# A change to a kernel

A Trainium2 kernel in raw Bass. Each change is traced through the code before it is run; then its result is given, and at the end why.

## The inputs

From the reference program:

~~~python
kernel_name = 'mk_gnn_preln_d4_gnn_r8_f17e12'
~~~

The reference program's inputs, by name, type and shape:

~~~text
x: float32 [256, 768]
src: int32 [4352]
dst: int32 [4352]
edge_type_3: int32 [4352]
edge_type_4: int32 [4352]
L0_gnn_query_embs: float32 [8, 64, 768]
L0_gnn_W_rel1: float32 [3, 768, 768]
L0_gnn_W_root1: float32 [768, 768]
L0_gnn_b1: float32 [768]
L0_gnn_W_rel2: float32 [3, 768, 768]
L0_gnn_W_root2: float32 [768, 768]
L0_gnn_b2: float32 [768]
L0_gnn_Wg: float32 [768, 1536]
L0_gnn_bg: float32 [768]
L0_gnn_Wq: float32 [768, 1536]
L0_gnn_bq: float32 [768]
L1_gnn_W1: float32 [4, 768, 768]
L1_gnn_root1: float32 [768, 768]
L1_gnn_b1: float32 [768]
L1_gnn_W2: float32 [4, 768, 768]
L1_gnn_root2: float32 [768, 768]
L1_gnn_b2: float32 [768]
L1_gnn_W3: float32 [4, 768, 768]
L1_gnn_root3: float32 [768, 768]
L1_gnn_b3: float32 [768]
L2_gnn_W1: float32 [768, 256]
L2_gnn_a_src1: float32 [4, 64]
L2_gnn_a_dst1: float32 [4, 64]
L2_gnn_b1: float32 [256]
L2_gnn_W2: float32 [256, 256]
L2_gnn_a_src2: float32 [1, 256]
L2_gnn_a_dst2: float32 [1, 256]
L2_gnn_b2: float32 [256]
L2_gnn_Wm1: float32 [256, 256]
L2_gnn_bm1: float32 [256]
L2_gnn_Wm2: float32 [256, 768]
L2_gnn_bm2: float32 [768]
L3_gnn_W1: float32 [768, 768]
L3_gnn_a_src1: float32 [8, 96]
L3_gnn_a_dst1: float32 [8, 96]
L3_gnn_b1: float32 [768]
L3_gnn_W2: float32 [768, 768]
L3_gnn_a_src2: float32 [1, 768]
L3_gnn_a_dst2: float32 [1, 768]
L3_gnn_b2: float32 [768]
~~~

## The kernel

This version passes the check below. Parts that the changes do not touch are left out, as marked.

~~~python
from contextlib import ExitStack
import concourse.bass as bass
from concourse import mybir
P = 128
N = 256
NT = N // P
F = 768
KC = F // P
FH = F // 2
E = 4352
EC = E // P
B, L = 8, 64
NB = N // B
LH = L // 2
R3, R4 = 3, 4
# ... lines 16 to 18 left out
ZU = 2
FOLDED = [s % 5 in (1, 3) for s in range(KC * B)]
STEPS = KC * B
NU = 33
NEG = -1.0e30
EPS = 1e-5
SLOPE = 0.2
F32, F32R, BF16 = mybir.dt.float32, mybir.dt.float32r, mybir.dt.bfloat16
I32, I16 = mybir.dt.int32, mybir.dt.int16
# ... lines 28 to 33 stand in the diff
GB_M1, GB_M2 = 512, 2304
PROJ = [(6, 256, 0, 30), (2, 256, 1536, 30), (2, 256, 2048, 30), (2, 768, 2560, 30), (6, 768, 0, 31), (6, 768, 0, 32)]
PTILE = [0, 3, 4, 5, 6, 9, 12]
class Chain:
    def __init__(self, eng, sem):
        self.eng, self.sem, self.n = eng, sem, 0
    def step(self, ins):
        self.n += 1
        ins.then_inc(self.sem, 1)
        self.eng.wait_ge(self.sem, self.n)
def build(nc, x, ei, qT, consts, brows, gbias, gavec, W, out):
    ctx = ExitStack()
    with ctx:
        at = [nc.sbuf_base]
        def place(size):
            o = (at[0] + 31) // 32 * 32
            at[0] = o + size
            return o
        def sb(name, shape, dt, off=None):
            size = 1
            for s in shape[1:]:
                size *= s
            size *= {F32: 4, F32R: 4, I32: 4, BF16: 2, I16: 2}[dt]
            o = place(size) if off is None else off
            return nc.alloc_sbuf_tensor_at(name, shape, dt, offset=o)
        def sem(name):
            return ctx.enter_context(nc.semaphore(name))
        ps = ctx.enter_context(nc.psum_tensor("ps", [P, 8, 512], F32))
        Wr = sb("w_raw", [P, 3, 2 * F], F32)
        Wh = sb("w_hi", [P, 3, 2 * F], F32R)
        Wl = sb("w_lo", [P, 3, 2 * F], F32R)
        y_off = place(12288)
        YTh = sb("yt_hi", [P, 2, KC, N], F32R, y_off)
        YTl = sb("yt_lo", [P, 2, KC, N], F32R)
        H = sb("h", [P, NT, F], F32)
        t_off = place(6144)
# ... lines 70 to 76 stand in the diff
        SELn = sb("sel_node", [P, 2, 1024], F32R)
        SELl = sb("sel_query", [P, 2, 512], F32R)
        selb = sb("sel_row", [P, SELK, P], F32R)
# ... lines 80 to 117 stand in the diff
        blkS = sb("blk_s", [8, 2048], F32, g_off)
        blkM = sb("blk_m", [8, 2048], F32, g_off + 8192)
        blkD = sb("blk_d", [8, 2048], F32, g_off + 16384)
        gout = sb("g_out", [P, NT, F], F32, y_off + 6144)
        elu_t = sb("elu_t", [P, NT, F], F32, g_off)
        s_const, s_edge, s_x, s_q, s_bias = (sem(n) for n in ("s_const", "s_edge", "s_x", "s_q", "s_bias"))
        s_raw = [sem(f"s_raw{j}") for j in range(3)]
        s_whi, s_wlo, s_used = sem("s_whi"), sem("s_wlo"), sem("s_used")
        s_cst = sem("s_cst")
        s_chain = sem("s_chain")
        s_achain = sem("s_achain")
        s_pchain = sem("s_pchain")
        s_var, s_rstd, s_norm = sem("s_var"), sem("s_rstd"), sem("s_norm")
        s_H, s_hhi, s_h = sem("s_H"), sem("s_hhi"), sem("s_h")
# ... lines 132 to 138 stand in the diff
        s_gate1, s_gate2 = sem("s_gate1"), sem("s_gate2")
        s_z, s_sig, s_mul, s_add, s_red = sem("s_z"), sem("s_sig"), sem("s_mul"), sem("s_add"), sem("s_red")
        s_qihi, s_qilo, s_tr, s_tanh, s_alpha = (sem(n) for n in ("s_qihi", "s_qilo", "s_tr", "s_tanh", "s_alpha"))
        s_x2, s_res, s_gv = sem("s_x2"), sem("s_res"), sem("s_gv")
        s_cntT, s_cnt = sem("s_cntT"), sem("s_cnt")
        p_H, p_t, p_hi, p_lo, p_out, p_ev = (sem(n) for n in ("p_H", "p_t", "p_hi", "p_lo", "p_out", "p_ev"))
        g_h, g_al, g_alT, g_blkS, g_ms, g_m, g_mT, g_blk, g_bc, g_zz, g_lk, g_sub, g_rl, g_ex, g_p, g_o, g_el, g_ex2 = (
            sem(n) for n in ("g_h", "g_al", "g_alT", "g_blkS", "g_ms", "g_m", "g_mT", "g_blk", "g_bc", "g_zz",
                             "g_lk", "g_sub", "g_rl", "g_ex", "g_p", "g_o", "g_el", "g_ex2"))
        s_fin, s_store = sem("s_fin"), sem("s_store")
        block = ctx.enter_context(nc.Block())
        def nodes(ap):
            return ap.rearrange("(t p) f -> p t f", p=P)
        def two_banks(nt):
            return ps[:, 2 * nt:2 * nt + 2, 0:FH]
        def halves(ap):
            return ap.rearrange("p (h f) -> p h f", h=2)
        def tile3(j):
            return ps[:, 4 + j, :].rearrange("p (k n) -> p k n", k=2)
        def wait_out(eng, group, t, U):
            if t == 0:
                eng.wait_ge(s_out, group + 1)
            else:
                eng.wait_ge(s_used, 3 * U + 3)
        @block.sync
        def _(sp):
# ... lines 165 to 167 left out
            sp.dma_start(const_in[:], consts).then_inc(s_const, 16)
            sp.dma_start(bias_in[:], brows).then_inc(s_bias, 16)
# ... lines 170 to 176 left out
            sp.dma_start(nodes(out), X[:]).then_inc(s_store, 16)
            sp.wait_ge(s_store, 16)
        @block.gpsimd
        def _(pool):
            ch = Chain(pool, s_pchain)
            def w_lo(U):
                for j in range(3):
                    w_lo_slab(U, j)
            def w_lo_slab(U, j):
                pool.wait_ge(s_whi, 3 * U + (j + 1))
                pool.tensor_tensor(Wl[:, j, :], Wr[:, j, :], Wh[:, j, :], ALU.subtract).then_inc(s_wlo, 1)
            def rstd(n):
                pool.wait_ge(s_var, n + 1)
                pool.tensor_tensor(small[:, 48:50], small[:, 44:46], mhalf[:], ALU.pow).then_inc(s_rstd, 1)
# ... lines 191 to 205 stand in the diff
            for h in range(2):
# ... lines 207 to 214 stand in the diff
                    w_lo(7 * i + (1 + v))
                for f in range(KC):
                    for b in range(B):
                        st = f * B + b
# ... lines 219 to 222 left out
                        pool.wait_ge(s_mul, ZU * (STEPS * i + (st + 1)))
                        if st >= 2:
                            pool.wait_ge(s_red, STEPS * i + (st - 1))
                        ins = pool.tensor_tensor(S[:, st % 2, :], PR[:, st % 2, 0:1024], PR[:, st % 2, 1024:2048],
                                                 ALU.add)
                        if FOLDED[st]:
                            ins.then_inc(s_fold, 1)
                            pool.wait_ge(s_fold, sum(FOLDED) * i + sum(FOLDED[:st + 1]))
                            s3 = S[:, st % 2, :].rearrange("p (n l) -> p n l", l=LH)
# ... lines 232 to 237 stand in the diff
                    w_lo(5 * i + (16 + v))
            rstd(2)
            w_lo(31)
            rstd(3)
            w_lo(32)
        @block.scalar
        def _(act):
            ch = Chain(act, s_achain)
            def copy(o, i):
                return act.activation(o, i, ACT.Copy)
            def w_hi_slab(U, j, first=False):
                act.wait_ge(s_raw[j], 16 * U + 16)
                if not first:
                    act.wait_ge(s_used, 3 * U + (j - 2))
                copy(Wh[:, j, :], Wr[:, j, :]).then_inc(s_whi, 1)
            def w_hi(U, first=False):
                for j in range(3):
                    w_hi_slab(U, j, first)
            def yt_hi(T, slot, scaled=None):
                for j in range(3):
                    if scaled is None:
                        act.wait_ge(s_yt, T + (j + 1))
                    else:
                        act.wait_ge(s_scale, scaled + (j + 1))
                    copy(YTh[:, slot, 2 * j:2 * j + 2, :], tile3(j)).then_inc(s_ythi, 1)
            def relu_norm(n, h_sem):
                act.wait_ge(s_norm, 2 * n + 2)
                for t in range(NT):
                    act.activation(H[:, t, :], H[:, t, :], ACT.Relu).then_inc(h_sem, 1)
            def h_hi(n):
                act.wait_ge(s_H, n)
                for t in range(NT):
# ... lines 270 to 276 stand in the diff
            w_hi(0, first=True)
            relu_norm(0, s_H)
            for t in range(2):
                for u in range(NT):
# ... lines 281 to 283 left out
                        wait_out(act, 2, u, 0)
                    for g in range(2):
                        copy(halves(QG[0:64, 4 * t + 2 * u + g, :]), ps[64 * g:64 * g + 64, 2 * u:2 * u + 2, 0:FH]
# ... lines 287 to 294 stand in the diff
                    if v < 3:
                        yt_hi(None, (v + 1) % 2, 9 * i + 3 * v)
                    w_hi(7 * i + (2 + v))
                for t in range(NT):
                    wait_out(act, 3 * i + 3, t, 7 * i + 4)
                    act.activation(halves(H[:, t, :]), two_banks(t), ACT.Relu).then_inc(s_H, 1)
                yt_hi(15 * i + 12, 0)
                w_hi(7 * i + 6)
                def hg_hi(pair):
# ... lines 304 to 306 left out
                    copy(halves(HG[0:64, pair, :]), ps[r:r + 64, 2 * (pair // 2):2 * (pair // 2) + 2, 0:FH]
                         ).then_inc(s_hghi, 1)
                hg_hi(0)
                hg_hi(1)
                for f in range(KC):
                    for b in range(B):
# ... lines 313 to 322 stand in the diff
                            w_hi_slab(7 * i + 8, (f - 3) // 2)
                        if f > 0 and b == 1:
                            act.wait_ge(s_red, STEPS * i + B * f)
                            copy(YTh[:, 1, f - 1, :], qiT[:, f - 1, :]).then_inc(s_qihi, 1)
                act.wait_ge(s_red, STEPS * i + STEPS)
                copy(YTh[:, 1, KC - 1, :], qiT[:, KC - 1, :]).then_inc(s_qihi, 1)
                act.wait_ge(s_tr, i + 1)
                tflat = ps[:, 4:7, :].rearrange("p b n -> p (b n)")
                for t in range(NT):
                    act.activation(tq[:, t, :], tflat[:, t * F:(t + 1) * F], ACT.Tanh).then_inc(s_tanh, 1)
                for t in range(NT):
                    wait_out(act, 3 * i + 5, t, 7 * i + 7)
                    act.activation(halves(alpha[:, t, :]), two_banks(t), ACT.Sigmoid).then_inc(s_alpha, 1)
# ... lines 336 to 342 stand in the diff
                yt_hi(15 * i + 30, 0)
                for v in range(5):
                    if v < 4:
                        yt_hi(None, (v + 1) % 2, 12 * i + (18 + 3 * v))
                    w_hi(5 * i + (16 + v))
                for t in range(NT):
                    wait_out(act, i + 9, t, 5 * i + 19)
                    act.activation(halves(H[:, t, :]), two_banks(t), ACT.Relu).then_inc(s_H, 1)
                h_hi(2 * i + 14)
            yt_hi(60, 0)
            for v in range(5):
# ... lines 354 to 362 stand in the diff
                    act.wait_ge(p_t, PTILE[q] + j + 1)
                    copy(YTh[:, 0, 2 * j:2 * j + 2, :], tile3(j)).then_inc(p_hi, 1)
            def gat(g, q):
                hn, c, _, _, _ = GAT[g]
                hv = hau[:, 0:NT * hn * (c + 1)].rearrange("p (t h c) -> p t h c", t=NT, h=hn)
                for t in range(NT):
                    act.wait_ge(p_out, 2 * q + t + 1)
                    if hn * c == F:
                        src = two_banks(t)
                        if hn == 1:
                            dst = halves(hv[:, t, 0, 0:c])
                            copy(dst, src).then_inc(g_h, 1)
                        else:
                            for u in range(2):
                                ins = copy(hv[:, t, 4 * u:4 * u + 4, 0:c],
                                           ps[:, 2 * t + u, 0:FH].rearrange("p (h c) -> p h c", c=c))
                            ins.then_inc(g_h, 1)
                    else:
                        copy(hv[:, t, :, 0:c], ps[:, 2 * t, 0:hn * c].rearrange("p (h c) -> p h c", c=c)).then_inc(g_h, 1)
# ... lines 382 to 404 left out
        def _(pe):
# ... lines 406 to 441 left out
            def transposed(src, sem_, chunks=KC):
                for j in range(chunks // 2):
                    for kk in range(2):
                        for t in range(NT):
                            k = 2 * j + kk
                            ins = pe.transpose(ps[:, 4 + j, kk * N + t * P:kk * N + (t + 1) * P],
                                               src[:, t, k * P:(k + 1) * P], ident[:])
# ... lines 449 to 461 left out
            def count_chunk(slot, last, ready):
                pe.wait_ge(s_oh, ready)
                for t in range(NT):
                    for u in range(2):
# ... lines 466 to 494 stand in the diff
                pe.wait_ge(s_H, 4 * i + 2)
                transposed(H, s_yt)
                pe.wait_ge(s_h, 2 * i + 2)
                aggregate(A3, 0, T)
                for v in range(4):
                    last_unit[0] = v == 3
                    product(U + v, v % 2, T + 3 * v, (0, i) if v == 0 else None)
                    if v < 2:
                        aggregate(A3, v + 1, T + 3 * (v + 1))
                pe.wait_ge(s_H, 4 * i + 4)
                transposed(H, s_yt)
                for j in range(3):
                    pe.wait_ge(s_wlo, 3 * (U + 4) + (j + 1))
                    pe.wait_ge(s_ytlo, T + (12 + j + 1))
# ... lines 509 to 516 left out
                for f in range(KC):
# ... lines 518 to 520 left out
                    for b in range(B):
                        st = f * B + b
                        if f == 0:
                            pe.wait_ge(s_hglo, 4 * i + (b // 2 + 1))
                        for u in range(ZU):
                            k = ZU * st + u
                            if k >= ZU:
                                pe.wait_ge(s_mul, ZU * STEPS * i + (k - 1))
                            for rows, sel in ((HG[:, b // 2, f * P:(f + 1) * P], SELn), (QG[:, b, f * P:(f + 1) * P], SELl)):
                                for h in range(2):
# ... lines 531 to 537 stand in the diff
                            if (f, b) == (0, 4):
                                pe.wait_ge(s_hglo, 4 * i + 4)
                                bias_mm(1, i)
# ... lines 541 to 552 left out
                pe.wait_ge(s_mul, ZU * STEPS * i + ZU * STEPS)
                pe.wait_ge(s_red, STEPS * i + STEPS)
                tflat = ps[:, 4:7, :].rearrange("p b n -> p (b n)")
                for t in range(NT):
                    for f in range(KC):
                        ins = pe.transpose(tflat[:, t * F + f * P:t * F + (f + 1) * P],
                                           qiT[:, f, t * P:(t + 1) * P], ident[:])
                ins.then_inc(s_tr, 1)
                pe.wait_ge(s_wlo, 3 * (U + 6) + 3)
                pe.wait_ge(s_qilo, 6 * i + 6)
                for t in range(NT):
# ... lines 564 to 581 stand in the diff
                    last_unit[0] = v == 4
                    product(U + v, v % 2, T + 3 * v, ((3, 0) if last else (2, i)) if v == 0 else None)
                    if v < 3:
                        aggregate(A4, v + 1, T + 3 * (v + 1))
                last_unit[0] = False
# ... lines 587 to 599 stand in the diff
                if q > 0:
                    pe.wait_ge(p_lo, PTILE[q])
                transposed(H, p_t, chunks)
                cols = ((0, 0, w),) if w <= 512 else ((0, 0, FH), (1, FH, FH))
# ... lines 604 to 661 left out
            project(5)
            gat(3)
        @block.vector
# ... lines 665 to 671 stand in the diff
                ch.step(ins)
                for t in range(NT):
                    ins = dve.bn_aggr(small[:, 24 + 2 * t:26 + 2 * t],
                                      small[:, 12 * t:12 * t + 12])
# ... lines 676 to 681 stand in the diff
                                      ALU.subtract, ALU.mult).then_inc(s_norm, 1)
            def h_lo(n):
                for t in range(NT):
                    dve.wait_ge(s_hhi, n + (t + 1))
                    TT(Hl[:, t, :], H[:, t, :], Hh[:, t, :], ALU.subtract).then_inc(s_h, 1)
            def yt_lo_tile(T, slot, j):
                dve.wait_ge(s_ythi, T + (j + 1))
                TT(YTl[:, slot, 2 * j:2 * j + 2, :], tile3(j), YTh[:, slot, 2 * j:2 * j + 2, :],
                   ALU.subtract).then_inc(s_ytlo, 1)
# ... lines 691 to 701 stand in the diff
            dve.wait_ge(s_const, 16)
            dve.tensor_copy(iota[:], const_in[:, C_IOTA:C_IOTA + N])
# ... lines 704 to 707 left out
            tmp = small[:, 64:64 + EC]
            for k, col, t0 in ((2, 2, 0), (3, 3, 0), (4, 3, 2)):
                ch.step(dve.tensor_scalar(tmp, edge_i[:, col, :], float(t0 + 1), PACK, ALU.is_equal, ALU.mult))
                ch.step(dve.scalar_tensor_tensor(out=ef(k), in0=edge_i[:, col, :], scalar=float(t0), in1=tmp,
                                                 op0=ALU.is_equal, op1=ALU.add))
            def onehots(c, slot, wait):
                if wait is not None:
                    dve.wait_ge(s_adj, wait)
                col = lambda k: (edge_f[:, k, c:c + 1] if isinstance(c, int) else edge_f[:, k, bass.DynSlice(c, 1)])
                dve.tensor_scalar(OH[:, slot, :], iota[:], col(0), None, ALU.is_equal)
                for k in range(3):
# ... lines 719 to 729 stand in the diff
            TT(Bias[32:32 + BIAS_ROWS, :], bias_in[:], Bias[0:BIAS_ROWS, :], ALU.subtract).then_inc(s_brow, 1)
            for t in range(2):
# ... lines 732 to 741 stand in the diff
                                  ALU.mult, ALU.add).then_inc(s_chain, 1)
            ch.n += NT
            dve.wait_ge(s_chain, ch.n)
            ch.step(dve.tensor_scalar(other[:], other[:], ROUND, -ROUND, ALU.add, ALU.add))
            dve.tensor_scalar(A3[:, :, 1, :], other[:, :, 0:N], MID, None, ALU.add)
            for k in range(2):
                dve.tensor_scalar(A4i[:, :, 2 * k + 1, :], other[:, :, (k + 1) * N:(k + 2) * N], MID, None, ALU.add)
            for t in range(NT):
                for k in range(3):
                    lo = k * N
                    while lo < (k + 1) * N:
                        hi = min((k + 1) * N, (lo // FH + 1) * FH)
                        dst = A3[:, t, 0, lo - k * N:hi - k * N] if k == 0 else A4i[:, t, 2 * (k - 1), lo - k * N:hi - k * N]
                        ins = dve.scalar_tensor_tensor(out=dst, in0=other[:, t, lo:hi], scalar=-PACK,
                                                       in1=ps[:, 4 + 2 * t + lo // FH, lo % FH:lo % FH + hi - lo],
                                                       op0=ALU.mult, op1=ALU.add)
                        lo = hi
            ch.step(ins)
            ch.step(TT(rest[:], A4i[:, :, 0, :], A4i[:, :, 1, :], ALU.add))
# ... lines 761 to 785 stand in the diff
                    r = 64 * (pair % 2)
                    TT(halves(HG[64:128, pair, :]), ps[r:r + 64, 2 * (pair // 2):2 * (pair // 2) + 2, 0:FH],
                       halves(HG[0:64, pair, :]), ALU.subtract).then_inc(s_hglo, 1)
                hg_lo(0)
                hg_lo(1)
                def reduce(st):
                    f, b = st // B, st % B
                    dve.wait_ge(s_add, STEPS * i + (st + 1))
                    dve.tensor_reduce(qiT[:, f, b * NB:(b + 1) * NB], S[:, st % 2, :].rearrange(
                        "p (n l) -> p n l", l=LH)[:, :, 0:LH // 2 if FOLDED[st] else LH],
                                      AX.X, ALU.add).then_inc(s_red, 1)
                def qi_lo(f):
                    dve.wait_ge(s_qihi, 6 * i + (f + 1))
                    TT(YTl[:, 1, f, :], qiT[:, f, :], YTh[:, 1, f, :], ALU.subtract).then_inc(s_qilo, 1)
                for st in range(STEPS):
                    f, b = st // B, st % B
                    if st in (1, 3):
                        hg_lo(2 + st // 2)
# ... lines 804 to 810 stand in the diff
                           qTf[:, f, l0:l0 + LH].unsqueeze(1).broadcast_to([P, NB, LH]), ALU.mult).then_inc(s_mul, 1)
                    if st >= 1:
                        reduce(st - 1)
                    if f > 0 and b == 2:
                        qi_lo(f - 1)
                reduce(STEPS - 1)
                qi_lo(KC - 1)
                for t in range(NT):
                    dve.wait_ge(s_tanh, 2 * i + (t + 1))
                    TT(tq[:, t, :], tq[:, t, :], H[:, t, :], ALU.subtract).then_inc(s_gate1, 1)
                for t in range(NT):
                    dve.wait_ge(s_gate1, 2 * i + (t + 1))
                    dve.wait_ge(s_alpha, 2 * i + (t + 1))
                    TT(tq[:, t, :], tq[:, t, :], alpha[:, t, :], ALU.mult).then_inc(s_gate2, 1)
                for t in range(NT):
# ... lines 826 to 855 stand in the diff
            ch.step(dve.tensor_copy(cnt[:, 0, :, :], cnt[:, 1, :, :]))
# ... lines 857 to 871 stand in the diff
                    dve.wait_ge(p_hi, PTILE[q] + j + 1)
                    TT(YTl[:, 0, 2 * j:2 * j + 2, :], tile3(j), YTh[:, 0, 2 * j:2 * j + 2, :],
                       ALU.subtract).then_inc(p_lo, 1)
            def gat(g, self_loop):
                hn, c, o_s, o_d, o_b = GAT[g]
                hc, w = hn * c, hn * N
                hv = hau[:, 0:NT * hn * (c + 1)].rearrange("p (t h c) -> p t h c", t=NT, h=hn)
                dve.wait_ge(g_h, 2 * g + 2)
                ch.step(dve.memset(hv[:, :, :, c:c + 1], 1.0))
                for t in range(NT):
                    for k, o in ((0, o_s), (1, o_d)):
                        tv = gtmp[:, 0:hc].rearrange("p (h c) -> p h c", h=hn)
                        ch.step(TT(tv, hv[:, t, :, 0:c], av[:, o:o + hc].rearrange("p (h c) -> p h c", h=hn), ALU.mult))
                        ins = dve.tensor_reduce(small[:, 64 + 16 * t + k * hn:64 + 16 * t + k * hn + hn], tv,
                                                AX.X, ALU.add)
# ... lines 887 to 912 left out
                dve.scalar_tensor_tensor(out=mx, in0=mx, scalar=SLOPE, in1=mx, op0=ALU.mult, op1=ALU.max).then_inc(g_m, 1)
# ... lines 914 to 917 left out
                for t in range(NT):
# ... lines 919 to 927 left out
                    TT(zt.rearrange("p (b n) -> p b n", b=nb_), zt.rearrange("p (b n) -> p b n", b=nb_), pm,
                       ALU.subtract).then_inc(g_sub, 1)
                for t in range(NT):
                    z3 = zb[:, t, 0:w].rearrange("p (h n) -> p h n", h=hn)
                    dve.wait_ge(g_ex, 2 * g + t + 1)
                    TT(z3, z3, cnt[:, self_loop, t, :].unsqueeze(1).broadcast_to([P, hn, N]), ALU.mult).then_inc(g_p, 1)
                for t in range(NT):
# ... lines 935 to 940 left out
                    else:
                        per = max(1, hn // 2)
                        nbk = 1 if hn == 1 else 2
                        for u in range(nbk):
# ... lines 945 to 948 left out
                            ch.step(TT(gout[:, t, u * per * c:(u + 1) * per * c].rearrange("p (h c) -> p h c", h=per),
                                       pv[:, :, 0:c], r_.unsqueeze(2).broadcast_to([P, per, c]), ALU.mult))
                    ch.step(TT(gout[:, t, 0:hc], gout[:, t, 0:hc], gb[:, o_b:o_b + hc], ALU.add))
            def relu_to_h(hc):
                for t in range(NT):
                    dve.tensor_scalar(H[:, t, 0:hc], gout[:, t, 0:hc], 0.0, None, ALU.max).then_inc(p_H, 1)
# ... lines 955 to 961 left out
            for t in range(NT):
                dve.wait_ge(p_out, 4 + t + 1)
                ch.step(TT(gout[:, t, 0:256], ps[:, 2 * t, 0:256], gb[:, GB_M1:GB_M1 + 256], ALU.add))
            relu_to_h(256)
            proj_lo(3)
            for t in range(NT):
# ... lines 968 to 974 stand in the diff
            ch.step(dve.tensor_scalar(H[:], gout[:], 0.0, None, ALU.max))
            dve.wait_ge(g_ex2, 1)
            for t in range(NT):
                dve.scalar_tensor_tensor(out=H[:, t, :], in0=elu_t[:, t, :], scalar=-1.0, in1=H[:, t, :],
                                         op0=ALU.add, op1=ALU.add).then_inc(p_H, 1)
            proj_lo(5)
            gat(3, 1)
            for t in range(NT):
                TT(X[:, t, :], X[:, t, :], gout[:, t, :], ALU.add).then_inc(s_fin, 1)
def kernel(**inputs):
# ... lines 985 to 988 left out
    def unit(w):
        return w.reshape(KC, P, F).transpose(1, 0, 2).reshape(P, 3, 2 * F)
# ... lines 991 to 1030 left out
~~~

## The check

Each version is built for the chip and then run in the instruction-level simulator with its race detector on. The run must end, and the outputs must be finite and agree with the reference within bounds. A version can fail by a data race, a semaphore race, a deadlock, NaN or inf, wrong values, a read of memory that it has not written, or a refusal by the build. The simulator fills memory that was never written with NaN and refuses most reads of bytes that still belong to an earlier tile.

## Change 1, to the kernel above

~~~diff
--- before.py
+++ after.py
@@ -28,6 +28,7 @@
 ALU, ACT, AX = mybir.AluOpType, mybir.ActivationFunctionType, mybir.AxisListType
 C_IOTA, C_P, C_P64, C_P32 = 0, N, N + 1, N + 2
 C_ALL = N + 3
+SLOTS = 8
 SELK = 8
 BIAS_ROWS = 4
 GAT = [(4, 64, 0, 256, 0), (1, 256, 512, 768, 256), (8, 96, 1024, 1792, 768), (1, 768, 2560, 3328, 1536)]
@@ -70,7 +71,10 @@
         qiT = sb("qi_t", [P, KC, N], F32, t_off)
         A3 = sb("a3", [P, NT, R3, N], F32R)
         A4i = sb("a4_i", [P, NT, R4, N], I16)
-        rinv3 = sb("rinv3", [P, R3, N], F32)
+        deg3 = sb("deg3", [P, R3, N], I16)
+        deg4 = sb("deg4", [P, R4, N], I16)
+        rinv = sb("rinv", [P, N], F32, t_off)
+        X = sb("x", [P, NT, F], F32)
         ident = sb("ident", [P, P], F32)
         ones = sb("ones", [P, P], F32R)
         onesf = sb("ones_f", [8, P], F32)
@@ -80,38 +84,37 @@
         Bias = sb("bias", [P, 2 * F], F32R)
         q_off = place(12288)
         qTf = sb("q_t", [P, KC, B * L], F32, q_off)
-        z_off = place(38912)
+        z_off = place(36864)
         HG = sb("hg", [P, B // 2, F], F32R, z_off)
         QG = sb("qg", [P, B, F], F32R, z_off + 4 * F * B // 2)
         g_off = place(24576)
         small = sb("small", [P, 128], F32)
         mhalf = sb("mhalf", [P, NT], F32)
-        const_in = sb("const_in", [P, C_ALL], F32, z_off)
-        bias_in = sb("bias_in", [BIAS_ROWS, 2 * F], F32, z_off + 2048)
+        bias_in = sb("bias_in", [BIAS_ROWS, 2 * F], F32, z_off + 12288)
         edge_i = sb("edge_i", [P, 4, EC], I32, t_off)
         edge_f = sb("edge_f", [P, 5, EC], F32, t_off + 16 * EC)
         oh_off = (t_off + 36 * EC + 31) // 32 * 32
         iota = sb("iota", [P, N], BF16, oh_off)
-        OH = sb("onehot_src", [P, 2, N], BF16, oh_off + 512)
-        V = sb("onehot_dst", [P, 2, 3 * N], BF16, oh_off + 1536)
-        off_l = sb("offset_l", [P, P], BF16, g_off)
-        off_r = sb("offset_r", [P, FH], BF16, g_off + 256)
-        other = sb("other_count", [P, NT, 3 * N], F32, g_off + 1024)
-        rest = sb("rest_count", [P, NT, N], F32, g_off + 1024 + 6144)
+        const_in = sb("const_in", [P, C_ALL], F32, oh_off + 1536)
+        OH = sb("onehot_src", [P, SLOTS, N], BF16, g_off)
+        V = sb("onehot_dst", [P, SLOTS, 3 * N], BF16, g_off + 2 * SLOTS * N)
+        A4t = sb("a4_setup", [P, NT, R4, N], F32R, g_off + 8 * SLOTS * N)
+        off_l = sb("offset_l", [P, P], BF16, oh_off + 512)
+        off_r = sb("offset_r", [P, FH], BF16, oh_off + 768)
+        other = sb("other_count", [P, NT, 3 * N], F32, z_off)
+        rest = sb("rest_count", [P, NT, N], F32, z_off + 6144)
         Hh = sb("h_hi", [P, NT, F], F32R, g_off)
         Hl = sb("h_lo", [P, NT, F], F32R, g_off + 6144)
         PR = sb("prod", [P, 2, 2048], F32, g_off)
         S = sb("sums", [P, 2, 1024], F32, g_off + 16384)
         alpha = sb("alpha", [P, NT, F], F32, g_off + 12288)
         tq = sb("tanh_q", [P, NT, F], F32, g_off + 18432)
-        X = sb("x", [P, NT, F], F32, z_off)
-        A4 = sb("a4", [P, NT, R4, N], F32R, z_off + 6144)
-        rinv4 = sb("rinv4", [P, R4, N], F32, z_off + 6144 + 8192)
-        av = sb("a_vec", [P, 4096], F32, z_off + 6144)
-        cnt = sb("count", [P, 2, NT, N], F32, z_off + 22528)
-        neg = sb("masked", [P, 2, NT, N], F32, z_off + 26624)
-        hau = sb("h_aug", [P, 1568], F32, z_off + 30720)
-        ald_sb = sb("ald_t", [8, N], F32, z_off + 36992)
+        A4 = sb("a4", [P, NT, R4, N], F32R, z_off)
+        hau = sb("h_aug", [P, 1568], F32, z_off)
+        ald_sb = sb("ald_t", [8, N], F32, z_off + 6400)
+        av = sb("a_vec", [P, 4096], F32, z_off + 8192)
+        cnt = sb("count", [P, 2, NT, N], F32, z_off + 24576)
+        neg = sb("masked", [P, 2, NT, N], F32, z_off + 28672)
         gb = sb("g_bias", [P, 3072], F32, q_off)
         zb = sb("attn", [P, 2, 2048], F32, g_off)
         gtmp = sb("gat_tmp", [P, 2048], F32, g_off + 16384)
@@ -132,7 +135,8 @@
         s_yt, s_scale, s_ythi, s_ytlo = sem("s_yt"), sem("s_scale"), sem("s_ythi"), sem("s_ytlo")
         s_qhi, s_qlo = sem("s_qhi"), sem("s_qlo")
         s_out = sem("s_out")
-        s_fold, s_brow = sem("s_fold"), sem("s_brow")
+        s_fold, s_brow, s_off, s_rv, s_a4t, s_a4 = (
+            sem(n) for n in ("s_fold", "s_brow", "s_off", "s_rv", "s_a4t", "s_a4"))
         s_qghi, s_qglo = sem("s_qghi"), sem("s_qglo")
         s_oh, s_adj, s_acount, s_deg, s_rinv = sem("s_oh"), sem("s_adj"), sem("s_acount"), sem("s_deg"), sem("s_rinv")
         s_hghi, s_hglo = sem("s_hghi"), sem("s_hglo")
@@ -191,15 +195,17 @@
             pool.memset(onesf[:], 1.0)
             pool.memset(off_l[:], MID / P)
             pool.memset(off_r[:], -PACK)
-            ch.step(pool.memset(mhalf[:], -0.5))
+            pool.memset(mhalf[:], -0.5).then_inc(s_off, 1)
             pool.wait_ge(s_const, 16)
             def equal(out_, count, rest_, col):
                 return pool.tensor_scalar(out_, count.broadcast_to(rest_), const_in[:, col:col + 1], None, ALU.is_equal)
             num = const_in[:, C_IOTA:C_IOTA + P]
             pool.tensor_scalar(ones[:], num, 0.0, 1.0, ALU.mult, ALU.add)
             pool.tensor_scalar(Bias[:], num[:, 0:1].broadcast_to([P, 2 * F]), 0.0, None, ALU.mult)
-            pool.tensor_scalar(ident[:], num, const_in[:, C_P:C_P + 1], None, ALU.is_equal)
             equal(selb[:], num[:, 0:SELK].unsqueeze(2), [P, SELK, P], C_P32)
+            pool.tensor_scalar(ident[:], num, const_in[:, C_P:C_P + 1], None, ALU.is_equal).then_inc(s_cst, 1)
+            w_lo(0)
+            rstd(0)
             for b in range(2):
                 equal(SELn[:, b, :].rearrange("p (n l) -> p n l", l=LH), num[:, b * NB:(b + 1) * NB].unsqueeze(2),
                       [P, NB, LH], C_P64)
@@ -207,8 +213,6 @@
                 ins = equal(SELl[:, h, :].rearrange("p (n l) -> p n l", l=LH),
                             num[:, h * LH:(h + 1) * LH].unsqueeze(1), [P, NB // 2, LH], C_P64)
             ins.then_inc(s_cst, 1)
-            w_lo(0)
-            rstd(0)
             w_lo(1)
             with pool.Fori(0, 2) as i:
                 for v in range(1, 6):
@@ -232,6 +236,8 @@
                             ins = pool.tensor_tensor(s3[:, :, 0:LH // 2], s3[:, :, 0:LH // 2], s3[:, :, LH // 2:LH], ALU.add)
                         ins.then_inc(s_add, 1)
                 w_lo_slab(7 * i + 8, 2)
+            pool.wait_ge(s_tr, 2)
+            pool.tensor_copy(A4[:], A4i[:]).then_inc(s_a4, 1)
             rstd(1)
             with pool.Fori(0, 3) as i:
                 for v in range(5):
@@ -270,7 +276,7 @@
                     copy(Hh[:, t, :], H[:, t, :]).then_inc(s_hhi, 1)
             act.dma_start(edge_i[:], ei).then_inc(s_edge, 16)
             act.dma_start(qTf[:], qT).then_inc(s_q, 16)
-            act.dma_start(H[:], nodes(x)).then_inc(s_x, 16)
+            act.dma_start(X[:], nodes(x)).then_inc(s_x, 16)
             act.wait_ge(s_q, 16)
             for t in range(2):
                 copy(YTh[:, t, :, :], qTf[:, :, t * N:(t + 1) * N]).then_inc(s_qhi, 1)
@@ -287,8 +293,11 @@
                              ).then_inc(s_qghi, 1)
                 if t == 0:
                     act.wait_ge(s_acount, 1)
+                    copy(A4t[:], A4i[:]).then_inc(s_a4t, 1)
                     h_hi(2)
-            w_hi(1)
+                    w_hi_slab(1, 0)
+            for j in (1, 2):
+                w_hi_slab(1, j)
             with act.Fori(0, 2) as i:
                 yt_hi(15 * i, 0)
                 for v in range(4):
@@ -313,10 +322,9 @@
                         st = f * B + b
                         if st in (1, 3):
                             hg_hi(2 + st // 2)
-                        for u in range(ZU):
-                            act.wait_ge(s_z, ZU * STEPS * i + (ZU * st + u + 1))
-                            act.activation(ps[:, 4 + 2 * u:6 + 2 * u, :], ps[:, 4 + 2 * u:6 + 2 * u, :],
-                                           ACT.Sigmoid).then_inc(s_sig, 1)
+                        for k in range(2 * ZU):
+                            act.wait_ge(s_z, 2 * ZU * STEPS * i + (2 * ZU * st + k + 1))
+                            act.activation(ps[:, 4 + k, :], ps[:, 4 + k, :], ACT.Sigmoid).then_inc(s_sig, 1)
                         if f in (1, 2, 3) and b == 0:
                             w_hi_slab(7 * i + 7, f - 1)
                         if f in (3, 5) and b == 1:
@@ -336,7 +344,8 @@
                 w_hi_slab(7 * i + 8, 2)
                 h_hi(4 * i + 6)
             act.wait_ge(s_h, 6)
-            act.dma_start(X[:], nodes(x)).then_inc(s_x2, 16)
+            act.dma_start(av[:], gavec.partition_broadcast(P)).then_inc(s_gv, 16)
+            act.dma_start(gb[:], gbias.partition_broadcast(P)).then_inc(s_gv, 16)
             relu_norm(1, s_H)
             h_hi(12)
             with act.Fori(0, 2) as i:
@@ -354,9 +363,6 @@
                 if v < 4:
                     yt_hi(None, (v + 1) % 2, 42 + 3 * v)
                 w_hi(26 + v)
-            act.wait_ge(s_res, 2)
-            act.dma_start(av[:], gavec.partition_broadcast(P)).then_inc(s_gv, 16)
-            act.dma_start(gb[:], gbias.partition_broadcast(P)).then_inc(s_gv, 16)
             relu_norm(2, p_H)
             def proj_hi(q):
                 for j in range(PTILE[q + 1] - PTILE[q]):
@@ -466,29 +472,39 @@
                         ins = pe.matmul(ps[:, 4 + 2 * t + u, 0:FH], OH[:, slot, t * P:(t + 1) * P],
                                         V[:, slot, u * FH:(u + 1) * FH], start=False, stop=last)
                 ins.then_inc(s_adj, 1)
-            pe.wait_ge(s_cst, 1)
+            pe.wait_ge(s_off, 1)
             for k in range(4):
                 pe.matmul(ps[:, 4 + k, 0:FH], off_l[:], off_r[:], start=True, stop=False)
-            with pe.Fori(0, EC // 2 - 1) as i:
-                for u in range(2):
-                    count_chunk(u, False, 2 * i + (u + 1))
-            for u in range(2):
-                count_chunk(u, u == 1, EC - 2 + u + 1)
+            def count_group(i):
+                for u in range(SLOTS):
+                    count_chunk(u, False, SLOTS * i + (u + 1))
+            with pe.Fori(0, 2) as i:
+                count_group(i)
             last_unit[0] = True
             pe.wait_ge(s_brow, 1)
             pe.wait_ge(s_qlo, 1)
             product(0, 0, None, (3, 1), release=False)
-            pe.wait_ge(s_acount, 1)
-            for r, bank, c in ((0, 4, 0), (1, 4, N), (2, 5, 0)):
-                for t in range(NT):
-                    ins = pe.matmul(ps[:, bank, c:c + N], ones[:], A3[:, t, r, :], start=(t == 0), stop=(t == 1))
-            ins.then_inc(s_deg, 1)
+            with pe.Fori(2, EC // SLOTS) as i:
+                count_group(i)
+            for c in range(EC // SLOTS * SLOTS, EC):
+                count_chunk(c % SLOTS, c == EC - 1, c + 1)
             pe.wait_ge(s_qlo, 2)
             pe.wait_ge(s_qglo, 4)
             product(0, 1, None, (3, 1))
             last_unit[0] = False
+            pe.wait_ge(s_acount, 1)
+            for r, bank, c in ((0, 4, 0), (1, 4, N), (2, 5, 0)):
+                for t in range(NT):
+                    ins = pe.matmul(ps[:, bank, c:c + N], ones[:], A3[:, t, r, :], start=(t == 0), stop=(t == 1))
+            pe.wait_ge(s_a4t, 1)
+            for r in range(R4):
+                for t in range(NT):
+                    ins = pe.matmul(ps[:, 6 + r // 2, (r % 2) * N:(r % 2 + 1) * N], ones[:], A4t[:, t, r, :],
+                                    start=(t == 0), stop=(t == 1))
+            ins.then_inc(s_deg, 1)
             pe.wait_ge(s_rinv, 1)
             pe.wait_ge(s_qglo, 8)
+            pe.wait_ge(s_cst, 2)
             with pe.Fori(0, 2) as i:
                 T = 15 * i
                 U = 7 * i + 1
@@ -531,7 +547,8 @@
                                     rhs = SELn[:, b % 2, h * 512:(h + 1) * 512] if sel is SELn else SELl[:, u, :]
                                     ins = pe.matmul(ps[:, 4 + 2 * u + h, :], rows, rhs,
                                                     start=sel is SELn, stop=sel is SELl)
-                            ins.then_inc(s_z, 1)
+                                    if sel is SELl:
+                                        ins.then_inc(s_z, 1)
                         if f < 3 and (f > 0 or b >= 4):
                             if b == (4 if f == 0 else 0):
                                 pe.wait_ge(s_wlo, 3 * (U + 5) + (f + 1))
@@ -564,18 +581,20 @@
                     for n, (o, a, b_) in enumerate(parts(1, KC - 1, t, slab_chunk(KC - 1))):
                         mm = pe.matmul(o, a, b_, start=False, stop=(n >= 4))
                     mm.then_inc(s_out if t == 0 else s_used, 1)
-            pe.wait_ge(s_acount, 2)
-            for r in range(R4):
-                for t in range(NT):
-                    ins = pe.matmul(ps[:, 4 + r // 2, (r % 2) * N:(r % 2 + 1) * N], ones[:], A4[:, t, r, :],
-                                    start=(t == 0), stop=(t == 1))
-            ins.then_inc(s_deg, 1)
-            pe.wait_ge(s_rinv, 2)
             def layer1(i, last):
                 T = 15 * i + 30
                 U = 5 * i + 15
                 pe.wait_ge(s_H, 2 * i + 12)
                 transposed(H, s_yt)
+                if last:
+                    pe.wait_ge(s_cnt, 1)
+                    for t in range(NT):
+                        for u in range(NT):
+                            ins = pe.transpose(ps[:, 7, t * N + u * P:t * N + (u + 1) * P],
+                                               cnt[:, 1, u, t * P:(t + 1) * P], ident[:])
+                    ins.then_inc(s_cntT, 1)
+                else:
+                    pe.wait_ge(s_a4, 1)
                 pe.wait_ge(s_h, 2 * i + 8)
                 aggregate(A4, 0, T)
                 for v in range(5):
@@ -587,13 +606,6 @@
             with pe.Fori(0, 2) as i:
                 layer1(i, False)
             layer1(2, True)
-            pe.wait_ge(s_cnt, 1)
-            for t in range(NT):
-                for u in range(NT):
-                    ins = pe.transpose(ps[:, 4, t * N + u * P:t * N + (u + 1) * P],
-                                       cnt[:, 1, u, t * P:(t + 1) * P], ident[:])
-            ins.then_inc(s_cntT, 1)
-            pe.wait_ge(s_cnt, 2)
             def project(q):
                 chunks, w, off, unit = PROJ[q]
                 pe.wait_ge(p_H, 2 * q + 2)
@@ -665,7 +677,7 @@
         def _(dve):
             ch = Chain(dve, s_chain)
             TT = dve.tensor_tensor
-            def norm(src, n):
+            def norm_stats(src):
                 for t in range(NT):
                     for h in range(2):
                         ins = dve.bn_stats(small[:, 12 * t + 6 * h:12 * t + 6 * h + 6], src[:, t, h * FH:(h + 1) * FH])
@@ -676,6 +688,7 @@
                 ch.step(ins)
                 mv = small[:, 24:28].rearrange("p (t s) -> p t s", t=NT)
                 dve.tensor_scalar(small[:, 44:46], mv[:, :, 1], EPS, None, ALU.add).then_inc(s_var, 1)
+            def norm_apply(src, n):
                 dve.wait_ge(s_rstd, n + 1)
                 for t in range(NT):
                     dve.tensor_scalar(H[:, t, :], src[:, t, :], small[:, 24 + 2 * t:25 + 2 * t], small[:, 48 + t:49 + t],
@@ -691,11 +704,13 @@
             def yt_root(T):
                 for j in range(3):
                     yt_lo_tile(T, 0, j)
-            def yt_relation(T, slot, rinv, r):
+            def yt_relation(T, slot, deg, r, nth):
+                dve.reciprocal(rinv[:], deg[:, r, :]).then_inc(s_rv, 1)
+                dve.wait_ge(s_rv, nth)
                 for j in range(4):
                     if j < 3:
                         dve.wait_ge(s_yt, T + (j + 1))
-                        TT(tile3(j), tile3(j), rinv[:, r, :].unsqueeze(1).broadcast_to([P, 2, N]),
+                        TT(tile3(j), tile3(j), rinv[:].unsqueeze(1).broadcast_to([P, 2, N]),
                            ALU.mult).then_inc(s_scale, 1)
                     if j > 0:
                         yt_lo_tile(T, slot, j - 1)
@@ -719,11 +734,8 @@
                     ins = dve.tensor_scalar(V[:, slot, k * N:(k + 1) * N], iota[:], col(1), col(2 + k),
                                             ALU.is_equal, ALU.mult)
                 ins.then_inc(s_oh, 1)
-            for c in range(2):
-                onehots(c, c, None)
-            with dve.Fori(1, EC // 4) as i:
-                for u in range(2):
-                    onehots(2 * i + u, u, 2 * i + (u - 1))
+            for u in range(SLOTS):
+                onehots(u, u, None)
             dve.wait_ge(s_bias, 16)
             dve.wait_ge(s_cst, 1)
             ch.step(dve.tensor_copy(Bias[0:BIAS_ROWS, :], bias_in[:]))
@@ -732,10 +744,20 @@
                 dve.wait_ge(s_qhi, t + 1)
                 TT(YTl[:, t, :, :], qTf[:, :, t * N:(t + 1) * N], YTh[:, t, :, :], ALU.subtract).then_inc(s_qlo, 1)
             dve.wait_ge(s_x, 16)
-            norm(H, 0)
-            with dve.Fori(EC // 4, EC // 2) as i:
-                for u in range(2):
-                    onehots(2 * i + u, u, 2 * i + (u - 1))
+            norm_stats(X)
+            with dve.Fori(1, EC // SLOTS) as i:
+                for u in range(SLOTS):
+                    onehots(SLOTS * i + u, u, SLOTS * (i - 1) + (u + 1))
+            norm_apply(X, 0)
+            def qg_lo(t):
+                for k in range(4 * t, 4 * t + 4):
+                    u, g = k % 4 // 2, k % 2
+                    dve.wait_ge(s_qghi, k + 1)
+                    TT(halves(QG[64:128, k, :]), ps[64 * g:64 * g + 64, 2 * u:2 * u + 2, 0:FH], halves(QG[0:64, k, :]),
+                       ALU.subtract).then_inc(s_qglo, 1)
+            for c in range(EC // SLOTS * SLOTS, EC):
+                onehots(c, c % SLOTS, c - SLOTS + 1)
+            qg_lo(0)
             dve.wait_ge(s_adj, EC)
             for t in range(NT):
                 dve.tensor_scalar(halves(other[:, t, :]), ps[:, 4 + 2 * t:6 + 2 * t, 0:FH], 1.0 / PACK, -E / PACK / 2,
@@ -761,25 +783,19 @@
             for a_, op in ((A4i[:, :, 2, :], ALU.add), (A4i[:, :, 3, :], ALU.add), (A3[:, :, 0, :], ALU.subtract)):
                 ch.step(TT(rest[:], rest[:], a_, op))
             TT(A3[:, :, 2, :], rest[:], A3[:, :, 1, :], ALU.subtract).then_inc(s_acount, 1)
-            def qg_lo(t):
-                for k in range(4 * t, 4 * t + 4):
-                    u, g = k % 4 // 2, k % 2
-                    dve.wait_ge(s_qghi, k + 1)
-                    TT(halves(QG[64:128, k, :]), ps[64 * g:64 * g + 64, 2 * u:2 * u + 2, 0:FH], halves(QG[0:64, k, :]),
-                       ALU.subtract).then_inc(s_qglo, 1)
-            qg_lo(0)
+            h_lo(0)
             dve.wait_ge(s_deg, 1)
-            ch.step(dve.tensor_scalar(rinv3[:, 0:2, :], ps[:, 4, :].rearrange("p (r n) -> p r n", r=2), 1.0, None, ALU.max))
-            dve.tensor_scalar(rinv3[:, 2, :], ps[:, 5, 0:N], 1.0, None, ALU.max).then_inc(s_rinv, 1)
+            ch.step(dve.tensor_scalar(deg3[:, 0:2, :], ps[:, 4, :].rearrange("p (r n) -> p r n", r=2), 1.0, None, ALU.max))
+            ch.step(dve.tensor_scalar(deg3[:, 2, :], ps[:, 5, 0:N], 1.0, None, ALU.max))
+            dve.tensor_scalar(deg4[:].rearrange("p (b r) n -> p b (r n)", b=2), ps[:, 6:8, :], 1.0, None,
+                              ALU.max).then_inc(s_rinv, 1)
             dve.wait_ge(s_rinv, 1)
-            ch.step(dve.reciprocal(rinv3[:], rinv3[:]))
-            h_lo(0)
             qg_lo(1)
             with dve.Fori(0, 2) as i:
                 T = 15 * i
                 yt_root(T)
                 for v in range(1, 4):
-                    yt_relation(T + 3 * v, v % 2, rinv3, v - 1)
+                    yt_relation(T + 3 * v, v % 2, deg3, v - 1, R3 * i + v)
                 yt_root(T + 12)
                 def hg_lo(pair):
                     dve.wait_ge(s_hghi, 4 * i + (pair + 1))
@@ -804,7 +820,7 @@
                     if st >= 2:
                         dve.wait_ge(s_add, STEPS * i + (st - 1))
                     for u in range(ZU):
-                        dve.wait_ge(s_sig, ZU * STEPS * i + (ZU * st + u + 1))
+                        dve.wait_ge(s_sig, 2 * (ZU * STEPS * i + (ZU * st + u + 1)))
                         l0 = b * L + u * LH
                         TT(PR[:, st % 2, u * 1024:(u + 1) * 1024].rearrange("p (n l) -> p n l", l=LH),
                            ps[:, 4 + 2 * u:6 + 2 * u, :].rearrange("p b (n l) -> p (b n) l", l=LH),
@@ -826,30 +842,31 @@
                     dve.wait_ge(s_gate2, 2 * i + (t + 1))
                     TT(H[:, t, :], H[:, t, :], tq[:, t, :], ALU.add).then_inc(s_H, 1)
                 h_lo(2 * i + 2)
-            dve.wait_ge(s_x2, 16)
             ch.step(TT(X[:], X[:], H[:], ALU.add))
-            norm(X, 1)
-            dve.tensor_copy(A4[:], A4i[:]).then_inc(s_acount, 1)
-            dve.wait_ge(s_deg, 2)
-            ch.step(dve.tensor_scalar(rinv4[:].rearrange("p (b r) n -> p b (r n)", b=2), ps[:, 4:6, :], 1.0, None, ALU.max))
-            dve.reciprocal(rinv4[:], rinv4[:]).then_inc(s_rinv, 1)
-            dve.wait_ge(s_rinv, 2)
+            norm_stats(X)
+            norm_apply(X, 1)
             h_lo(6)
             def layer1(i):
                 T = 15 * i + 30
                 yt_root(T)
                 for v in range(1, 5):
-                    yt_relation(T + 3 * v, v % 2, rinv4, v - 1)
+                    if not isinstance(i, int) or v != 2:
+                        pass
+                    else:
+                        attention_counts()
+                    yt_relation(T + 3 * v, v % 2, deg4, v - 1, 2 * R3 + (R4 * i + v))
+            def attention_counts():
+                dve.wait_ge(s_cntT, 1)
+                cT = ps[:, 7, :].rearrange("p (t n) -> p t n", t=NT)
+                ch.step(dve.tensor_copy(neg[:, 0, :, :], cT))
+                for t in range(NT):
+                    ins = TT(neg[:, 0, t, t * P:(t + 1) * P], neg[:, 0, t, t * P:(t + 1) * P], ident[:], ALU.add)
+                ch.step(ins)
+                dve.tensor_scalar(neg[:, 1, :, :], cT, 0.0, NEG, ALU.is_equal, ALU.mult)
+                ch.step(dve.tensor_scalar(neg[:, 0, :, :], neg[:, 0, :, :], 0.0, NEG, ALU.is_equal, ALU.mult))
             with dve.Fori(0, 2) as i:
                 layer1(i)
                 h_lo(2 * i + 8)
-            layer1(2)
-            for t in range(NT):
-                wait_out(dve, 11, t, 29)
-                TT(halves(X[:, t, :]), halves(X[:, t, :]), two_banks(t), ALU.add).then_inc(s_res, 1)
-            dve.wait_ge(s_res, 2)
-            norm(X, 2)
-            dve.wait_ge(s_rinv, 2)
             ch.step(TT(cnt[:, 1, :, :], A4i[:, :, 0, :], A4i[:, :, 1, :], ALU.add))
             ch.step(TT(cnt[:, 1, :, :], cnt[:, 1, :, :], A4i[:, :, 2, :], ALU.add))
             ch.step(TT(cnt[:, 1, :, :], cnt[:, 1, :, :], A4i[:, :, 3, :], ALU.add))
@@ -857,15 +874,13 @@
             for t in range(NT):
                 ins = TT(cnt[:, 0, t, t * P:(t + 1) * P], cnt[:, 0, t, t * P:(t + 1) * P], ident[:], ALU.add)
             ins.then_inc(s_cnt, 1)
-            dve.wait_ge(s_cntT, 1)
-            cT = ps[:, 4, :].rearrange("p (t n) -> p t n", t=NT)
-            ch.step(dve.tensor_copy(neg[:, 0, :, :], cT))
+            layer1(2)
             for t in range(NT):
-                ins = TT(neg[:, 0, t, t * P:(t + 1) * P], neg[:, 0, t, t * P:(t + 1) * P], ident[:], ALU.add)
-            ch.step(ins)
-            dve.tensor_scalar(neg[:, 1, :, :], cT, 0.0, NEG, ALU.is_equal, ALU.mult)
-            dve.tensor_scalar(neg[:, 0, :, :], neg[:, 0, :, :], 0.0, NEG, ALU.is_equal, ALU.mult).then_inc(s_cnt, 1)
-            dve.wait_ge(s_cnt, 2)
+                wait_out(dve, 11, t, 29)
+                TT(halves(X[:, t, :]), halves(X[:, t, :]), two_banks(t), ALU.add).then_inc(s_res, 1)
+            dve.wait_ge(s_res, 2)
+            norm_stats(X)
+            norm_apply(X, 2)
             dve.wait_ge(s_gv, 32)
             def proj_lo(q):
                 for j in range(PTILE[q + 1] - PTILE[q]):
@@ -968,7 +983,8 @@
                 dve.wait_ge(p_out, 6 + t + 1)
                 ch.step(TT(halves(gout[:, t, :]), two_banks(t), halves(gb[:, GB_M2:GB_M2 + F]), ALU.add))
             ch.step(TT(X[:], X[:], gout[:], ALU.add))
-            norm(X, 3)
+            norm_stats(X)
+            norm_apply(X, 3)
             proj_lo(4)
             gat(2, 1)
             dve.tensor_scalar(elu_t[:], gout[:], 0.0, None, ALU.min).then_inc(g_el, 2)
~~~

### Trace

**Step 1. Hunks.**
- SLOTS = 8.
- rinv3 becomes deg3/deg4 (I16); one rinv [P, N] sits at t_off; X gets its own space.
- z shrinks to 36864. OH/V get 8 slots in g, A4t follows. const_in, off_l and off_r go to t; other and rest go to z; A4, hau, av, cnt and neg move within z.
- New s_off, s_rv, s_a4t, s_a4.
- Pool: s_off, two s_cst increments, w_lo(0)/rstd(0) earlier, A4 copy after s_tr 2.
- Act: X load at start, A4t copy, w_hi_slab(1, 0) early, per-bank sigmoid, av/gb loads earlier.
- PE: count groups around product(0, 0), one degree block in banks 4-7, s_z per bank, count transposes in bank 7.
- DVE: norm split, 8-slot one-hots, yt_relation with reciprocal, attention_counts inside layer1(2).

**Step 2. Space.** In bytes: Wr, Wh, Wl 55296; YTh, YTl 24576; H and t 12288 (92160). A3 6144, A4i 4096, deg3 1536, deg4 2048, X 6144 (112128). ident, ones, onesf 1536; SELn 8192; SELl 4096; selb 4096; Bias 6144 (136192). q 12288, z 36864, g 24576, small 512, mhalf 8 gives 210440. The Trainium skill's SBUF page gives 224 KiB less 16 KiB of scratch, 212992. This leaves 2552 for `nc.sbuf_base`, which is not printed. It fits if the base is small.

**Step 3. Overlays.** g: OH 0..4096, V 4096..16384, A4t 16384..24576. t: edge_f ends at 1224, oh_off is 1248, iota to 1760, off_l to 2016, off_r to 2784, const_in to 3820, below 6144. z: other 0..6144, rest to 8192, bias_in 12288..18432. Later A4 0..8192, av 8192..24576, cnt to 28672, neg to 32768, with hau to 6272 and ald_sb 6400..7424. All fit.

**Step 4. bias_in lies under QG; can Act overwrite it too early?** QG is copied from product(0, 0), which PE starts after `pe.wait_ge(s_brow, 1)`, and s_brow rises on the DVE instruction that last reads bias_in. Ordered.

**Step 5. mhalf lost its chained wait; is rstd(0) a same-engine read with nothing between?** rstd(0) waits s_var 1. DVE raises that after `dve.wait_ge(s_cst, 1)`, and s_cst 1 is on a Pool instruction after the memset on every core. That path carries the order. The same s_cst 1 covers Bias, selb, ones and ident; SELn and SELl are read only after `pe.wait_ge(s_cst, 2)`. off_l and off_r precede the mhalf memset carrying s_off.

**Step 6. Slots.** EC = 34, EC // SLOTS = 4. DVE writes chunks 0..7 free. In the loop i = 1, u = 0 waits s_adj 1 for chunk 8; i = 2 waits 9..16; i = 3, u = 7 waits 24 for chunk 31. Then c = 32 waits 25 and c = 33 waits 26. Chunk c-8 finishes at s_adj c-7, equal each time. PE waits s_oh 1..16, 17..32, 33, 34, matching. product(0, 0) writes banks 0-3, so its first-matmul flag does not clear the counts in 4-7.

**Step 7. Does the new order close a cycle?** DVE chunks 24..31 need s_adj 17..24, hence product(0, 0), which needs Wh, Wl, s_qlo and s_brow. Act makes s_qhi and w_hi(0) before relu_norm(0) blocks on s_norm. Pool runs w_lo(0) before rstd(0), and s_qlo and s_brow precede DVE's loop. So PE proceeds; norm_apply then frees Act. DVE emits chunks 32 and 33 before qg_lo(0). PE reaches `pe.wait_ge(s_qglo, 4)` after the last chunk, while DVE takes s_adj 34 and gives s_acount. Act copies A4t, then Hh; its w_hi_slab(1, 0) waits s_used 1 from product(0, 1), which needs nothing more of Act. PE's s_a4t wait was served before that. DVE's h_lo(0) needs s_hhi only. No cycle. The inner release lines of product are left out.

**Step 8. Hh and Hl over OH/V.** h_hi(2) follows `act.wait_ge(s_acount, 1)`, and acount follows s_adj 34, so PE's last read is over.

**Step 9. Degrees.** A3 goes to banks 4 and 5, A4t to 6 and 7; DVE read the counts before s_acount. The single s_deg is on the last matmul. deg4 views [P, 2, 512] against ps[:, 6:8, :]. Degrees are whole numbers at most 4352, exact in I16, and at least 1, so the reciprocal is finite. The I16 targets are SBUF, so the 4-byte PSUM write rule is untouched; VectorE converts integer inputs to fp32.

**Step 10. rinv.** s_rv waits are 1..3, 4..6, then 6 + 4i + v: 7..10, 11..14, 15..18, one per reciprocal. Could a reciprocal overwrite rinv under the previous multiply? Each relation ends with yt_lo_tile(2), waiting s_ythi, whose Act copy waited s_scale of that tile. qiT shares those bytes: its PE readers finish before s_tr and s_tanh, and Act's copies before qi_lo. edge_f's last reader is an earlier one-hot, whose s_oh PE consumed.

**Step 11. Sigmoid split.** PE increments s_z after SELl for h = 0 and h = 1: four per st, banks 4..7 in k order. Act waits 4·48·i + 4st + k + 1: first 1..4; i = 1, st = 0 gives 193; last 384. s_sig follows; DVE waits 2·(96i + 2st + u + 1): first 2, last 384. PE may write bank 5 while Act holds bank 4, but these are separate banks. Reuse is still gated by s_mul.

**Step 12. A4 over HG.** Pool waits s_tr 2. PE issues that transpose after every HG read, and the Trainium skill's tensor engine page has matmuls complete in program order. PE reads A4 after `pe.wait_ge(s_a4, 1)`. Act reaches the av and gb loads after s_h 6, behind the last gate step's s_mul, s_tr and s_tanh, so QG and qTf are dead.

**Step 13. X.** Loaded once; norm_stats waits s_x. The removed s_x2 wait stood before X + H; H's writes are covered because h_lo waited s_hhi, itself after s_H.

**Step 14. Counts.** DVE makes cnt after its loop and before layer1(2); PE waits s_cnt 1 there, transposes into bank 7, raises s_cntT, then aggregates into banks 4-6. DVE waits s_cntT before relation 2, which PE has already passed. The removed s_cnt 2 wait protected bank 4; bank 7 is next written in the attention part, after p_H. ch.step appears only with integer i, so no chain count is frozen in a loop. neg[:, 1] is followed by a chained step before use.

**Step 15. Weighing.** No count, overlay or order fails in the printed lines. The riskiest access is Pool's A4 write over HG, closed by `pool.wait_ge(s_tr, 2)`. Residual risk lies in the 2552-byte margin and the left-out lines. The forecast is a pass.

Verdict before the run: it passes the check (chance of passing: 77 in 100).

### Result

The version passed the check.

## Why change 1 passed

A near version failed with a data race:

~~~text
RaceCondition: Single-core race (core 0)
WRITE(qg_71) without proper synchronization with prior op READ(const_in_74) which is Pool instruction #18, but this WRITE is only synchronized with Pool instructions through #17.
Prior Instruction I-167 :  PL TensorScalarPtr out=[dt.float32r@sel_node_65_set:[[2048, 128], [1, 1024]]] in=[dt.float32@const_in_74_set:[[259, 128], [1, 32], [0, 32]], dt.float32@const_in_74_set+257:[[259, 128], [1, 1]]] op0=AluOpType.is_equal reverse0=False op1=AluOpType.bypass reverse1=False apply_transpose=False is_tensor_scalar_addr=False is_scalar_tensor_tensor=False is_tensor_tensor_scan=False negate_second_output=False 
[cut]
~~~

From that version to this one:

~~~diff
--- before.py
+++ after.py
@@ -91,5 +91,4 @@
         small = sb("small", [P, 128], F32)
         mhalf = sb("mhalf", [P, NT], F32)
-        const_in = sb("const_in", [P, C_ALL], F32, z_off + 12288 + 6144)
         bias_in = sb("bias_in", [BIAS_ROWS, 2 * F], F32, z_off + 12288)
         edge_i = sb("edge_i", [P, 4, EC], I32, t_off)
@@ -97,4 +96,5 @@
         oh_off = (t_off + 36 * EC + 31) // 32 * 32
         iota = sb("iota", [P, N], BF16, oh_off)
+        const_in = sb("const_in", [P, C_ALL], F32, oh_off + 1536)
         OH = sb("onehot_src", [P, SLOTS, N], BF16, g_off)
         V = sb("onehot_dst", [P, SLOTS, 3 * N], BF16, g_off + 2 * SLOTS * N)
~~~

The weakest point is `const_in`, because this change lets Pool read it later. SELn and SELl are now built after the `ident` instruction that raises `s_cst` to 1, with `w_lo(0)` and `rstd(0)` in between.

`QG` spans z bytes 12288..36864, and its slice 2 is 18432..21504. The near version put `const_in` at `z_off + 12288 + 6144`, bytes 18432..19468, inside that slice. `QG` writes follow `product(0, 0)`, which PE starts after `pe.wait_ge(s_brow, 1)`. That wait reaches Pool through DVE's `dve.wait_ge(s_cst, 1)`. Both `QG` writers also come later than Pool's `rstd(0)`: Act copies `QG` after `relu_norm(0, s_H)`, and DVE runs `qg_lo(0)` after `norm_apply(X, 0)`, which waits for `s_rstd`. No printed wait orders them after the SELn and SELl builds that follow `rstd(0)`. The message agrees: the `qg_71` write is synchronized through Pool #17, while the SELn read is #18. #17 is the `rstd(0)` instruction and #18 the first SELn build. The writing instruction is not printed.

`const_in = sb("const_in", [P, C_ALL], F32, oh_off + 1536)` moves it to t bytes 2784..3820. There `rinv` ends at 1024. `qiT` covers those bytes, but `reduce` writes it only in the main loop, behind matmuls that follow `pe.wait_ge(s_cst, 2)`, and the second increment is on the last SELl instruction.

The passing kernel had `const_in` at `z_off`, bytes 0..1036 under `HG`, not under `QG`. The deciding rule, that a write needs an ordered path from every earlier read, comes from the message. Behaviour on a chip: not run.

The trace in hindsight. The forecast was right. Steps 3 and 5 carry most of the decision: step 3 places `const_in` at t bytes 2784..3820, and step 5 puts every SELn and SELl use behind `pe.wait_ge(s_cst, 2)`. The trace never joined them. Step 4 asked about early `QG` writes for `bias_in` alone, and no step asked who overwrites `const_in` while Pool still builds SELn and SELl.

The byte sums, slot waits, `s_z` values 193 and 384 and `s_rv` values recount correctly.

The pass settles the 2552-byte margin for the unprinted `nc.sbuf_base`. Steps 7 and 14 leaned on left-out lines, the release in `product` and later bank 7 writers; the run reports no fault there.

To carry over. When setup reads of a constant move behind an earlier semaphore increment, list every later writer of the bytes under that constant and check that each is ordered after the last read, not just after the first increment.
